# Two-layer GRU and mixture kernel: bias placement split over two steps, and the mixture's activations split by token piece

A Trainium2 kernel in raw Bass, reviewed for correctness before it was run.

## The reference

~~~python
import numpy as np
import jax
import jax.numpy as jnp
def _softmax(x, axis=-1):
    return jax.nn.softmax(x, axis=axis)
def _gelu(x):
    return jax.nn.gelu(x, approximate=True)
def _silu(x):
    return jax.nn.silu(x)
def _sigmoid(x):
    return jax.nn.sigmoid(x)
def _layernorm(x, axis=-1, eps=1e-05):
    m = jnp.mean(x, axis=axis, keepdims=True)
    v = jnp.var(x, axis=axis, keepdims=True)
    return (x - m) / jnp.sqrt(v + eps)
def _scatter_add(tgt, idx, src, axis=0):
    return tgt.at[idx].add(src)
def _segment_sum(src, seg, n):
    return jax.ops.segment_sum(src, seg, n)
kernel_name = 'mk_cond_resid_d2_seqx_r4_e79b26'
def setup_inputs(seed: int=0):
    np.random.seed(seed)
    _w = jnp.asarray
    def _rec_inputs():
        import jax
        import jax.numpy as jnp
        _rk = jax.random.key(seed)
        x = -0.0003929 + 0.9999 * jax.random.normal(jax.random.fold_in(_rk, 1), (2, 1024, 256), jnp.float32)
        _lenS = 1024 - jax.random.randint(jax.random.fold_in(_rk, 7), (2,), 0, max(1, 1024 // 4) + 1, jnp.int32)
        _lenS2 = 1024 - jax.random.randint(jax.random.fold_in(_rk, 8), (2,), 0, max(1, 1024 // 4) + 1, jnp.int32)
        cond_1024 = 0.00513981 + 1.0024 * jax.random.normal(jax.random.fold_in(_rk, 11), (2, 256), jnp.float32)
        return (x, cond_1024)
    x, cond_1024 = _rec_inputs()
    def _L0_cond_setup():
        import jax, jax.numpy as jnp
        import numpy as np
        EMBED = 256
        HID = 256
        B, T = (32, 128)
        def _gru_layer(x, Wih, Whh, bih, bhh):
            H = Whh.shape[1]
            xg = jnp.einsum('bti,gi->tbg', x, Wih) + bih
            def step(h, xt):
                hg = h @ Whh.T + bhh
                xr, xz, xn = jnp.split(xt, 3, axis=-1)
                hr, hz, hn = jnp.split(hg, 3, axis=-1)
                r = jax.nn.sigmoid(xr + hr)
                z = jax.nn.sigmoid(xz + hz)
                n = jnp.tanh(xn + r * hn)
                h_new = (1.0 - z) * n + z * h
                return (h_new, h_new)
            h0 = jnp.zeros((x.shape[0], H), dtype=x.dtype)
            _, ys = jax.lax.scan(step, h0, xg)
            return jnp.transpose(ys, (1, 0, 2))
        key = jax.random.key(seed)
        ks = jax.random.split(key, 16)
        s_in = 1.0 / np.sqrt(EMBED)
        s_h = 1.0 / np.sqrt(HID)
        return {'x': jax.random.normal(ks[0], (B, T, EMBED), jnp.float32), 'context': jax.random.normal(ks[1], (B, HID), jnp.float32), 'W_in': jax.random.uniform(ks[2], (HID, EMBED), jnp.float32, -s_in, s_in), 'b_in': jax.random.uniform(ks[3], (HID,), jnp.float32, -s_in, s_in), 'Wih0': jax.random.uniform(ks[4], (3 * HID, HID), jnp.float32, -s_h, s_h), 'Whh0': jax.random.uniform(ks[5], (3 * HID, HID), jnp.float32, -s_h, s_h), 'bih0': jax.random.uniform(ks[6], (3 * HID,), jnp.float32, -s_h, s_h), 'bhh0': jax.random.uniform(ks[7], (3 * HID,), jnp.float32, -s_h, s_h), 'Wih1': jax.random.uniform(ks[8], (3 * HID, HID), jnp.float32, -s_h, s_h), 'Whh1': jax.random.uniform(ks[9], (3 * HID, HID), jnp.float32, -s_h, s_h), 'bih1': jax.random.uniform(ks[10], (3 * HID,), jnp.float32, -s_h, s_h), 'bhh1': jax.random.uniform(ks[11], (3 * HID,), jnp.float32, -s_h, s_h), 'W_out': jax.random.uniform(ks[12], (EMBED, HID), jnp.float32, -s_h, s_h), 'b_out': jax.random.uniform(ks[13], (EMBED,), jnp.float32, -s_h, s_h), 'W_gate': jax.random.uniform(ks[14], (HID, HID), jnp.float32, -s_h, s_h), 'b_gate': jax.random.uniform(ks[15], (HID,), jnp.float32, -s_h, s_h)}
    _L0_cond_all = _L0_cond_setup()
    _L0_cond_in = {k: v for k, v in _L0_cond_all.items() if k in ('W_in', 'b_in', 'Wih0', 'Whh0', 'bih0', 'bhh0', 'Wih1', 'Whh1', 'bih1', 'bhh1', 'W_out', 'b_out', 'W_gate', 'b_gate')}
    del _L0_cond_all
    def _L1_cond_setup():
        import jax, jax.numpy as jnp
        import numpy as np
        D, HS, HE, E, K = (256, 512, 256, 8, 2)
        B, T = (4, 256)
        N_SHARED = 1
        key = jax.random.key(seed)
        ks = jax.random.split(key, 9)
        g = lambda k, shape, s: jax.random.normal(k, shape, jnp.float32) * s
        return {'x': g(ks[0], (B, T, D), 1.0), 't_emb': g(ks[1], (B, D), 1.0), 'router_W': g(ks[2], (2 * D, E), 0.01), 'router_bias': jnp.zeros((E,), jnp.float32), 'w1': g(ks[3], (D, HS), 0.02), 'w3': g(ks[4], (D, HS), 0.02), 'w2': g(ks[5], (HS, D), 0.02), 'W1e': g(ks[6], (E, D, HE), 0.02), 'W2e': g(ks[7], (E, HE, D), 0.02)}
    _L1_cond_all = _L1_cond_setup()
    _L1_cond_in = {k: v for k, v in _L1_cond_all.items() if k in ('router_W', 'router_bias', 'w1', 'w3', 'w2', 'W1e', 'W2e')}
    del _L1_cond_all
    return {'x': x, 'cond_1024': cond_1024, 'L0_cond_W_in': _L0_cond_in['W_in'], 'L0_cond_b_in': _L0_cond_in['b_in'], 'L0_cond_Wih0': _L0_cond_in['Wih0'], 'L0_cond_Whh0': _L0_cond_in['Whh0'], 'L0_cond_bih0': _L0_cond_in['bih0'], 'L0_cond_bhh0': _L0_cond_in['bhh0'], 'L0_cond_Wih1': _L0_cond_in['Wih1'], 'L0_cond_Whh1': _L0_cond_in['Whh1'], 'L0_cond_bih1': _L0_cond_in['bih1'], 'L0_cond_bhh1': _L0_cond_in['bhh1'], 'L0_cond_W_out': _L0_cond_in['W_out'], 'L0_cond_b_out': _L0_cond_in['b_out'], 'L0_cond_W_gate': _L0_cond_in['W_gate'], 'L0_cond_b_gate': _L0_cond_in['b_gate'], 'L1_cond_router_W': _L1_cond_in['router_W'], 'L1_cond_router_bias': _L1_cond_in['router_bias'], 'L1_cond_w1': _L1_cond_in['w1'], 'L1_cond_w3': _L1_cond_in['w3'], 'L1_cond_w2': _L1_cond_in['w2'], 'L1_cond_W1e': _L1_cond_in['W1e'], 'L1_cond_W2e': _L1_cond_in['W2e']}
def reference(x, cond_1024, L0_cond_W_in, L0_cond_b_in, L0_cond_Wih0, L0_cond_Whh0, L0_cond_bih0, L0_cond_bhh0, L0_cond_Wih1, L0_cond_Whh1, L0_cond_bih1, L0_cond_bhh1, L0_cond_W_out, L0_cond_b_out, L0_cond_W_gate, L0_cond_b_gate, L1_cond_router_W, L1_cond_router_bias, L1_cond_w1, L1_cond_w3, L1_cond_w2, L1_cond_W1e, L1_cond_W2e):
    import jax
    import jax.numpy as jnp
    def _L0_cond_ref(x, context, W_in, b_in, Wih0, Whh0, bih0, bhh0, Wih1, Whh1, bih1, bhh1, W_out, b_out, W_gate, b_gate):
        import jax, jax.numpy as jnp
        import numpy as np
        EMBED = 256
        HID = 256
        B, T = (32, 128)
        def _gru_layer(x, Wih, Whh, bih, bhh):
            H = Whh.shape[1]
            xg = jnp.einsum('bti,gi->tbg', x, Wih) + bih
            def step(h, xt):
                hg = h @ Whh.T + bhh
                xr, xz, xn = jnp.split(xt, 3, axis=-1)
                hr, hz, hn = jnp.split(hg, 3, axis=-1)
                r = jax.nn.sigmoid(xr + hr)
                z = jax.nn.sigmoid(xz + hz)
                n = jnp.tanh(xn + r * hn)
                h_new = (1.0 - z) * n + z * h
                return (h_new, h_new)
            h0 = jnp.zeros((x.shape[0], H), dtype=x.dtype)
            _, ys = jax.lax.scan(step, h0, xg)
            return jnp.transpose(ys, (1, 0, 2))
        ctx = context[:, None, :]
        mixed = jnp.tanh(jnp.einsum('bte,he->bth', x, W_in) + b_in + ctx)
        h1 = _gru_layer(mixed, Wih0, Whh0, bih0, bhh0)
        h2 = _gru_layer(h1, Wih1, Whh1, bih1, bhh1)
        gate = jax.nn.sigmoid(jnp.einsum('bh,gh->bg', context, W_gate) + b_gate)
        gated = gate[:, None, :] * h2 + h2
        return jnp.einsum('bth,eh->bte', gated, W_out) + b_out
    def _L1_cond_ref(x, t_emb, router_W, router_bias, w1, w3, w2, W1e, W2e):
        import jax, jax.numpy as jnp
        import numpy as np
        D, HS, HE, E, K = (256, 512, 256, 8, 2)
        B, T = (4, 256)
        N_SHARED = 1
        Bb, Tt, C = x.shape
        xf = x.reshape(-1, C)
        tf = jnp.broadcast_to(t_emb[:, None, :], (Bb, Tt, C)).reshape(-1, C)
        N = xf.shape[0]
        shared = jax.nn.silu(xf @ w1) * (xf @ w3) @ w2
        s = jax.nn.sigmoid((jnp.concatenate([xf, tf], axis=-1) @ router_W).astype(jnp.float32))
        sel_scores = s + router_bias
        _, topk_idx = jax.lax.top_k(sel_scores, K)
        s_sel = jnp.take_along_axis(s, topk_idx, axis=1)
        denom = s_sel.sum(axis=1, keepdims=True)
        gates = jnp.where(denom > 1e-09, s_sel / (denom + 1e-09), 1.0 / K).astype(x.dtype)
        combine = jnp.zeros((N, E), x.dtype).at[jnp.arange(N)[:, None], topk_idx].add(gates)
        h = jax.nn.gelu(jnp.einsum('nc,ech->enh', xf, W1e), approximate=False)
        y = jnp.einsum('enh,ehc->enc', h, W2e)
        routed = jnp.einsum('ne,enc->nc', combine, y)
        return ((shared + routed) / (N_SHARED + K)).reshape(Bb, Tt, C)
    x = x + _L0_cond_ref(x, cond_1024, L0_cond_W_in, L0_cond_b_in, L0_cond_Wih0, L0_cond_Whh0, L0_cond_bih0, L0_cond_bhh0, L0_cond_Wih1, L0_cond_Whh1, L0_cond_bih1, L0_cond_bhh1, L0_cond_W_out, L0_cond_b_out, L0_cond_W_gate, L0_cond_b_gate)
    x = x + _L1_cond_ref(x, cond_1024, L1_cond_router_W, L1_cond_router_bias, L1_cond_w1, L1_cond_w3, L1_cond_w2, L1_cond_W1e, L1_cond_W2e)
    return x
_drawn_inputs = setup_inputs
def setup_inputs(seed=0):
    import zlib
    import numpy as np
    out = dict(_drawn_inputs(seed))
    spreads = {'L1_cond_router_bias': (0.0, 0.587)}
    factors = {'L0_cond_b_in': 8.0,
     'L0_cond_bih0': 3.219,
     'L0_cond_bhh0': 8.0,
     'L0_cond_bhh1': 3.757,
     'L0_cond_W_gate': 3.904,
     'L0_cond_b_gate': 60.505,
     'L1_cond_router_W': 8.0,
     'L1_cond_w1': 7.059,
     'L1_cond_w3': 6.929,
     'L1_cond_w2': 6.919,
     'L1_cond_W1e': 4.468,
     'L1_cond_W2e': 4.341}
    for name, (base, spread) in spreads.items():
        noise = np.random.default_rng([zlib.crc32(name.encode()), seed]).standard_normal(out[name].shape)
        drawn = base * np.exp(spread * noise) if base else spread * noise
        out[name] = jnp.asarray(drawn.astype(out[name].dtype))
    for name, factor in factors.items():
        out[name] = (out[name] * factor).astype(out[name].dtype)
    return out
~~~

## The kernel before

This version passed the check below.

Parts that the change does not touch are left out, as marked.

~~~python
from contextlib import ExitStack
import concourse.bass as bass
from concourse import mybir
from concourse.alu_op_type import AluOpType as ALU
ACT = mybir.ActivationFunctionType
AX = mybir.AxisListType
F32 = mybir.dt.float32
P = 128
B, T, D = 2, 1024, 256
KT = D // P
NQ = 4
U = D // NQ
UB = U // 32
NGATE = 4
CH = 16
ROWS = CH * B
GROUPS = 6 * [8 * CH] + [7 * CH, 5 * CH, 4 * CH]
LAG = CH + 3
SHORT = 56 * CH
ELT = 4
ROW = 2 + UB * ELT
STEP = B * ROW
HS, E, HE = 512, 8, 256
TB = 512
TG = max(GROUPS) * B
SH = HS // P
UNITS = [("s", i) for i in range(SH)] + [("e", i) for i in range(E)]
def places_biases(t):
    return CH <= t < T - CH
def r_first(l, t):
    s = t + LAG * l
    return s % CH not in ((0, 4, 8, 12) if s >= SHORT else (4, 12))
def projection_pieces(l):
    return {4: 0, 12: 1} if l == 0 else {0: 0, 1: 1}
def mixing_pieces():
    free = [s for s in range(1, GROUPS[0]) if s % CH > 2]
    pieces = [(i, q, kt) for i in range(KT, KT * B * T // TB) for q in range(2) for kt in range(KT)]
    return dict(zip(free, pieces))
class Mixture:
    def __init__(self, first, steps, window):
        self.first, self.end, self.steps, self.window = first, first + steps, steps, window
        self.begin = self.end + LAG + 5
        self.sparse = window >= GROUPS[0]
        self.pieces = range(2 if steps > 5 * CH else 1)
        self.y_done = f"y{KT - 1}{self.pieces[-1]}"
        self.ops = {k: [] for k in ("pe", "act", "dve")}
        self.when, self.value, self.engine, self.signals = {}, {}, {}, {}
    def transfer(self, name, after, took):
        self.when[name], self.engine[name], self.value[name] = self.when[after] + took, "spread", 32
        self.signals[name] = after
    def add(self, engine, name, waits, issue, beside=False, even=False):
        last = self.ops[engine][-1][0] if self.ops[engine] else -1
        gap = lambda w: 2 if engine == "pe" and self.engine[w] != "pe" else 0 if engine != "pe" and self.engine[w] == "pe" else 1
        h = max([self.when[w] + gap(w) for w in waits] + [last + (0 if beside else 1)])
        while self.busy(engine, h) or even and self.sparse and h % 2:
            h += 1
        assert h < 2 * self.window, (name, h)
        done_before = [n for n, e in self.engine.items() if e == engine and self.half(n) == h // self.window]
        self.when[name], self.engine[name], self.value[name] = h, engine, len(done_before) + 1
        self.ops[engine].append((h, name, waits, issue))
    def busy(self, engine, h):
        j, part = (h // 2 + self.begin) % CH, h % 2
        if engine == "pe":
            return j in projection_pieces(part ^ 1) or part == 1 and (self.sparse or self.window > 5 * CH and j % 8 != 6)
        if engine == "act":
            return ((j - LAG) if part else j) % CH == 2 or self.sparse and part == 1
        return (j, part) in ((13, 0), (1, 1), (2, 1))
    def half(self, name):
        return self.when[self.signals.get(name, name)] // self.window
    def total(self, engine, half):
        return sum(1 for n, e in self.engine.items() if e == engine and self.half(n) == half)
    def past_half(self, engine, half):
        mine = [o for o in self.ops[engine] if o[0] // self.window == half]
        late = [k for k, o in enumerate(mine) if any(self.half(w) != half for w in o[2])]
        if late or half == 0:
            k = max(late, default=0)
            return half, k + 1, mine[k][0]
        before = [o for o in self.ops[engine] if o[0] // self.window == half - 1]
        return half - 1, len(before), before[-1][0]
    def past_slot(self, half):
        return max(max(self.past_half(k, half)[2] for k in self.ops), half * self.window) // 2
def gru_moe_kernel(nc, a, out):
    with ExitStack() as ctx:
        def sb(name, *shape):
            return ctx.enter_context(nc.sbuf_tensor(name, list(shape), F32))
        def sem(name):
            return ctx.enter_context(nc.semaphore(name))
        w_in = sb("w_in", P, KT, D)
        w_x = [sb(f"w_x{l}", P, KT, NQ, 3 * U) for l in range(2)]
        w_h = [sb(f"w_h{l}", P, KT, NQ, 3 * U) for l in range(2)]
        biases = [sb(f"biases{l}", P, NGATE * U) for l in range(2)]
        w_out = sb("w_out", P, KT, D)
        w_gate = sb("w_gate", P, KT, D)
# ... lines 94 to 122 left out
        NB = TG // 32
# ... lines 124 to 143 left out
        weights = nc.dram_tensor("weights", (E, TG), F32, kind="Internal").ap()
        banks = [ctx.enter_context(nc.psum_tensor(f"bank{i}", [P, 512], F32)) for i in range(8)]
# ... lines 146 to 168 left out
        KINDS = ("r", "pe", "turn", "for_n", "n", "for_h", "h", "pool", "bias", "x", "xn", "go")
        sets = [[{k: sem(f"s_{k}{l}_{p}") for k in KINDS} for p in range(2)] for l in range(2)]
        m_sets = [{k: sem(f"m_{k}_{p}") for k in ("pe", "dve", "act", "spread", "out", "go")} for p in range(2)]
        def numbers(semaphores):
            nums = [s.num for s in semaphores.values()]
            assert nums == list(range(nums[0], nums[0] + len(nums)))
            return range(nums[0], nums[0] + len(nums))
# ... lines 176 to 179 left out
        NTB = B * T // TB
        def load_x(sp, nb):
            sp.dma_start(x_t[:, :, nb * TB:(nb + 1) * TB], a["x_t"][:, :, nb * TB:(nb + 1) * TB]).then_inc(s_xld[nb], 16)
        def own_rows(j):
            return slice(B * j, B * j + B)
        def cell_part(ap, e):
            return ap.rearrange("p (r x) -> p r x", x=ROW)[:, :, 2 + e::ELT]
# ... lines 187 to 194 left out
        def schedule(s0, n):
            for s in range(s0, s0 + n):
                yield s, (s if s < T else None), (s - LAG if 0 <= s - LAG < T else None)
        def by_columns(pe, ps, w, x, start, stop):
            for g in range(NQ):
                strip = slice(32 * g, 32 * g + 32)
                mm = pe.matmul(ps[strip], w[:, strip], x, start=start, stop=stop, tile_position=(0, 32 * g),
                               skip_group_check=True)
# ... lines 203 to 217 left out
        def place_biases(pe, l):
            for p in range(2):
                for g in range(NQ):
                    strip = slice(32 * g, 32 * g + 32)
                    pe.matmul(sums[l][p][strip], ones[:, :], w_b[l][:, g, :], start=p == 0, stop=False,
                              tile_position=(0, 32 * g), skip_group_check=True)
                    mm = pe.matmul(r_sums[l][p][strip], ones[:, :], w_b[l][:, g, 2 * U:3 * U], start=p == 0, stop=False,
                                   tile_position=(0, 32 * g), skip_group_check=True)
            mm.then_inc(s_bps, 1)
        def project_all(pe, l, p, kt):
            for g in range(NQ):
                mm = pe.matmul(sums[l][p][32 * g:32 * g + 32, U:], stage[l][:, kt, :], w_x[l][:, kt, g, :],
                               start=False, stop=False, tile_position=(0, 32 * g), skip_group_check=True)
            return mm
        def recur(pe, l, t):
            p, j = t // CH % 2, t % CH
            s = sets[l][p]
            if j:
                pe.wait_ge(s["h"], j)
            elif t >= CH:
                pe.wait_ge(sets[l][1 - p]["h"], CH)
            if j == 0:
                pe.wait_ge(sets[l][1 - p]["xn"], 1)
            if j == CH - 1 and (l == 0 or t < T - 1):
                pe.wait_ge(s["go"], 1)
            if r_first(l, t):
                for kt in range(KT):
                    for g in range(NQ):
                        mm = pe.matmul(r_sums[l][p][32 * g:32 * g + B * (j + 1)], state_tile(l, j, kt), w_h[l][:, kt, g, 2 * U:],
                                       start=False, stop=False, tile_position=(0, 32 * g), skip_group_check=True)
                mm.then_inc(s["r"], 1)
            if j == 3 and places_biases(t):
                pe.wait_ge(s["bias"], 1)
            width = 2 * U if r_first(l, t) else 3 * U
            for kt in range(KT):
                for g in range(NQ):
                    mm = pe.matmul(sums[l][p][32 * g:32 * g + B * (j + 1), 0:width], state_tile(l, j, kt), w_h[l][:, kt, g, 0:width],
                                   start=False, stop=False, tile_position=(0, 32 * g), skip_group_check=True)
            mm.then_inc(s["pe"], 1)
        def project_at(pe, l, s, staged):
            kt = projection_pieces(l)[s % CH]
            p = s // CH % 2
            t = s if l == 0 else s - 1 - LAG
            if kt == 0:
                pe.wait_ge(sets[0][p]["pool"], staged)
                if l == 1 and s // CH == 1:
                    pe.wait_ge(s_wld[1], 16 * len(gru_loads[1]))
                if t >= CH:
                    pe.wait_ge(sets[l][p]["bias"], 1)
            if t >= 0:
                pe.wait_ge(sets[l][p]["turn"], 2 * (t % CH) + 2)
            mm = project_all(pe, l, 1 - p, kt)
            if kt == KT - 1:
                mm.then_inc(sets[l][p]["x"], 1)
        def pe_slots(pe, s0, n, base):
            for s, t0, t1 in schedule(s0, n):
                j = s % CH
                if t0 is not None:
                    recur(pe, 0, t0)
                if s in MIXING:
                    mix_input(pe, *MIXING[s])
                if j in projection_pieces(1) and CH <= s < T + CH:
                    project_at(pe, 1, s, 1)
                mixture_at(pe, "pe", s, 0, base)
                if t1 is not None:
                    recur(pe, 1, t1)
                if j in projection_pieces(0) and s < T - CH:
                    project_at(pe, 0, s, 2)
                mixture_at(pe, "pe", s, 1, base)
        def blocks(ap):
            return ap.rearrange("p (b i) -> p b i", i=32)
        def take_r(v, l, p):
            v.tensor_copy(r_sums[l][p], sums[l][p][:, 2 * U:3 * U])
        def take_n(v, l, p):
            v.transpose(n_second[l][p][:, :, :, 2].rearrange("p i b -> p b i"),
                        blocks(sums[l][p][:, 3 * U:])).then_inc(sets[l][1 - p]["xn"], 1)
        def dve_turn_r(v, l, t):
            p, j = t // CH % 2, t % CH
            s = sets[l][p]
            if r_first(l, t):
                v.wait_ge(s["r"], sum(r_first(l, i) for i in range(t - j, t + 1)))
                at = r_sums[l][p]
            else:
                v.wait_ge(s["pe"], j + 1)
                at = sums[l][p][:, 2 * U:3 * U]
            if j == CH - 1 and t < T - 1:
                v.wait_ge(s["go"], 1)
            v.transpose(r_pre[l][:].rearrange("p i b -> p b i"), blocks(at)).then_inc(s["turn"], 1)
        def dve_turn_nz(v, l, t):
            p, j = t // CH % 2, t % CH
            s = sets[l][p]
            v.wait_ge(s["pe"], j + 1)
            if j == 0:
                v.wait_ge(sets[l][1 - p]["xn"], 1)
            v.transpose(n_first[l][:, :, :, 2].rearrange("p i b -> p b i"), blocks(sums[l][p][:, 0:U])).then_inc(s["for_n"], 1)
            v.transpose(z_pre[l][:].rearrange("p i b -> p b i"), blocks(sums[l][p][:, U:2 * U])).then_inc(s["turn"], 1)
        def dve_n(v, l, t):
            p, j = t // CH % 2, t % CH
            s = sets[l][p]
            own = own_rows(j)
            v.wait_ge(s["for_n"], 2 * (j + 1))
            v.tensor_tensor_scan(n_scan[l], n_first[l][:, own].rearrange("p i b e -> p (i b e)"),
                                 n_second[l][p][:, own].rearrange("p i b e -> p (i b e)"), 0.0, ALU.mult, ALU.add)\
                .then_inc(s["n"], 1)
        def dve_h(v, l, t):
            p, j = t // CH % 2, t % CH
            s = sets[l][p]
            v.wait_ge(s["for_h"], 2 * (j + 1))
            if j == CH // 2:
                v.wait_ge(s["pool"], 1)
            v.tensor_tensor_scan(step_cells(l, (j + 1) % CH, 0), factors[l][:, 2:], step_cells(l, j), 0.0, ALU.mult, ALU.add)\
                .then_inc(s["h"], 1)
        def dve_slots(v, s0, n, base):
            for s, t0, t1 in schedule(s0, n):
                c, j = divmod(s, CH)
                p = c % 2
                if t0 is not None and r_first(0, t0):
                    dve_turn_r(v, 0, t0)
                if 0 <= s - 1 - LAG < T:
                    dve_h(v, 1, s - 1 - LAG)
                if t0 is not None and not r_first(0, t0):
                    dve_turn_r(v, 0, t0)
                if t0 is not None:
                    dve_turn_nz(v, 0, t0)
                    if j == 13 and t0 < T - CH:
                        v.wait_ge(sets[0][p]["x"], 1)
                        take_r(v, 0, 1 - p)
                    dve_n(v, 0, t0)
                    if j == 13 and t0 < T - CH:
                        take_n(v, 0, 1 - p)
                mixture_at(v, "dve", s, 0, base)
                if t0 is not None:
                    dve_h(v, 0, t0)
# ... lines 351 to 353 left out
                if CH <= s < T + CH and j == 1:
                    v.wait_ge(sets[1][p]["x"], 1)
                    take_r(v, 1, 1 - p)
                if t1 is not None:
                    dve_n(v, 1, t1)
                if CH <= s < T + CH and j == 2:
                    take_n(v, 1, 1 - p)
                mixture_at(v, "dve", s, 1, base)
        def act_r(act, l, t):
            p, j = t // CH % 2, t % CH
            s = sets[l][p]
            own = own_rows(j)
            act.wait_ge(s["turn"], 2 * j + 1)
            if j == CH - 1 and t < T - 1:
                act.wait_ge(s["go"], 1)
            act.activation(n_second[l][p][:, own, :, 0], r_pre[l][:, own], ACT.Tanh, scale=0.5).then_inc(s["for_n"], 1)
        def act_zn(act, l, t):
            p, j = t // CH % 2, t % CH
            s = sets[l][p]
            act.wait_ge(s["turn"], 2 * j + 2)
            act.activation(cell_part(factors[l][:], 2), z_pre[l][:, own_rows(j)], ACT.Tanh, scale=0.5)
            act.wait_ge(s["n"], j + 1)
            n = n_scan[l].rearrange("p (i b e) -> p i b e", i=B, e=3)[:, :, :, 2:]
            to = step_rows(l, j).rearrange("p (i x) -> p i x", x=ROW)[:, :, 2:].rearrange("p i (b e) -> p i b e", e=ELT)[:, :, :, 0::2]
            act.activation(to, n.to_broadcast([P, B, UB, 2]), ACT.Tanh).then_inc(s["for_h"], 1)
            if j == 2 and places_biases(t):
                act.activation(sums[l][1 - p], biases[l][:], ACT.Identity).then_inc(s["bias"], 1)
        def mixed_tanh(act, i, b):
            nb, m = divmod(i, KT)
            if b == 0:
                act.wait_ge(s_mps, i + 1)
            act.activation(mixed[:, m, nb * TB + b:(nb + 1) * TB:B], banks[4 + i % 3][:, b::B], ACT.Tanh,
                           bias=in_bias[:, m, b:b + 1]).then_inc(s_mix, 1)
        def act_slots(act, s0, n, base):
            for s, t0, t1 in schedule(s0, n):
                done = MIXING[s - 1][0] if s - 1 in MIXING and MIXING[s - 1][1:] == (1, KT - 1) else None
                if t0 is not None:
                    act_r(act, 0, t0)
                if t0 is not None:
                    act_zn(act, 0, t0)
                if done is not None:
                    mixed_tanh(act, done, 0)
                mixture_at(act, "act", s, 0, base)
                if t1 is not None:
                    act_r(act, 1, t1)
                    act_zn(act, 1, t1)
                if done is not None:
                    mixed_tanh(act, done, 1)
                mixture_at(act, "act", s, 1, base)
        def pool_await(pool, l, t):
            p, j = t // CH % 2, t % CH
            if j:
                pool.wait_ge(sets[l][p]["h"], j)
            elif t:
                pool.wait_ge(sets[l][1 - p]["go"], 1)
                pool.wait_ge(sets[l][1 - p]["h"], CH)
        def pool_half(pool, l, t):
            p, j = t // CH % 2, t % CH
            pool.tensor_scalar(cell_part(step_rows(l, j), 3), cell_part(step_rows(l, j), 1), 0.5, None, ALU.mult)\
                .then_inc(sets[l][p]["for_h"], 1)
        HALF = ROWS // 2
        def copy_first(pool, to, l):
            pool.tensor_copy(to[:, :, 0:HALF], held(l)[:, :, B:HALF + B])
        def copy_second(pool, to, l, done):
            pool.tensor_copy(to[:, :, HALF:ROWS - B], held(l)[:, :, HALF + B:])
            pool.tensor_copy(to[:, :, ROWS - B:], held(l)[:, :, 0:B]).then_inc(done, 1)
        def gate_history(pool, mix, piece, done):
            kt, b = divmod(piece, B)
            rows = hist[:, kt, ROWS + mix.first * B + b:ROWS + mix.end * B:B]
            gated = pool.tensor_scalar(rows, rows, gate1[:, kt, b:b + 1], None, ALU.mult)
            if piece == KT * B - 1:
                gated.then_inc(done, 1)
        def pool_slots(pool, s0, n, base):
            for s, t0, t1 in schedule(s0, n):
                c, j = divmod(s, CH)
                p = c % 2
                if s <= T and j == 0:
                    pool_await(pool, 0, s)
                    copy_second(pool, stage[1][:], 0, sets[0][p]["pool"])
                if t0 is not None:
                    if j:
# ... lines 435 to 438 left out
                    if j == 0:
                        if c % (TB // ROWS) == TB // ROWS - 1 and c < T // CH - 1:
                            pool.wait_ge(s_mix, B * KT * ((c + 1) * ROWS // TB + 1))
                        pool.tensor_copy(stage[0][:], mixed[:, :, bass.ds(base + (c + 1) * ROWS, ROWS)])\
                            .then_inc(sets[0][p]["pool"], 1)
                if t1 is not None:
                    pool_await(pool, 1, t1)
# ... lines 446 to 452 left out
                    for mix in mixtures:
                        if 0 <= t1 - mix.end < KT * B:
                            done = sets[1][mix.end // CH % 2]["pool"]
                            if t1 == mix.end:
                                pool.wait_ge(done, 1)
                            gate_history(pool, mix, t1 - mix.end, done)
                if s == T + LAG:
                    pool.wait_ge(sets[1][1]["h"], CH)
                    copy_second(pool, hist[:, :, T * B:T * B + ROWS], 1, s_hist)
                    pool.wait_ge(s_hist, 1)
                    for piece in range(KT * B):
                        gate_history(pool, mixtures[-1], piece, s_hist)
        def sp_slots(sp, s0, n, base):
            for s, t0, t1 in schedule(s0, n):
# ... lines 467 to 490 left out
                if m == mix.when["comb_t"] // 2:
                    wait_for(sp, mix, "comb_t")
                    sp.dma_start(weights[:, 0:n], comb_t[0:E, 0:n]).then_inc(spread, 16)
                if m == mix.when["comb_t"] // 2 + 1:
                    sp.wait_ge(spread, 16)
                    sp.dma_start(c_all[:, :, 0:n], weights[:, 0:n].partition_broadcast(P)).then_inc(spread, 16)
                if m == mix.when[mix.y_done] // 2:
                    wait_for(sp, mix, mix.y_done)
# ... lines 499 to 507 left out
        def wait_for(eng, mix, name):
            eng.wait_ge(m_sets[mix.half(name)][mix.engine[name]], mix.value[name])
        def mixture_at(eng, engine, s, part, base):
            mix = in_window(s)
            if mix is None:
                return
            h = (s - mix.begin) * 2 + part
            for at, name, waits, issue in mix.ops[engine]:
                if at != h:
                    continue
                for w in waits:
                    wait_for(eng, mix, w)
                half = h // mix.window
                if name == "out00" and mix is mixtures[0]:
                    eng.wait_ge(s_mld, 16 * len(late_loads))
                    eng.wait_ge(s_mix, B * NTB * KT)
                if name == "out00" and mix is not mixtures[0]:
                    eng.wait_ge(m_sets[1]["dve"], before(mix).value[before(mix).y_done])
                if name == "out00":
                    eng.wait_ge(sets[1][mix.end // CH % 2]["pool"] if mix is not mixtures[-1] else s_hist, 2)
                if mix.value[name] == mix.total(engine, half) and not (mix is mixtures[-1] and half == 1):
                    eng.wait_ge(m_sets[half]["go"], 1)
                issue(eng, mix.first * B).then_inc(m_sets[half][engine], 1)
        def product(ps, w, x, start, stop):
            if ps.shape[0] < P:
                return lambda pe, col: pe.matmul(ps, w, x, start=start, stop=stop, skip_group_check=True)
            return lambda pe, col: by_columns(pe, ps, w, x, start, stop)
        TILES = dict(x2=x2, y=y, mid=mid, score_th=score_th, scores=scores, comb_t=comb_t, c_all=c_all)
        BLOCKS = dict(by_tok=by_tok, top=top, rest=rest, equal=equal, lead=lead, mask=mask, sel=sel, denom=denom, big=big,
                      recip=recip, tie=tie, comb=comb)
        def views(n):
            cut = {k: t[..., 0:n] for k, t in TILES.items()}
            cut.update((k, t[:, :, 0:n // 32] if k == "by_tok" else t[:, 0:n // 32]) for k, t in BLOCKS.items())
            cut.update(acc=acc[:, :, 0:n], ups=[t[:, :, 0:n] for t in ups], act_t=[t[:, :, 0:n] for t in act_t], hid=[t[:, :, 0:n] for t in hid])
            return cut
        def plan(mix, x2, y, mid, score_th, scores, comb_t, c_all, by_tok, top, rest, equal, lead, mask, sel, denom, big, recip,
                 tie, comb, acc, ups, act_t, hid):
            TG = mix.steps * B
            TH, NB = TG // len(mix.pieces), TG // 32
            LAST = mix.pieces[-1]
            def tokens(q):
                return slice(TH * q, TH * q + TH)
            for m in range(KT):
                for kt in range(KT):
                    mix.add("pe", f"out{m}{kt}", (), lambda pe, col, m=m, kt=kt: by_columns(
                        pe, ups[0][:, m], feature_tile(w_out[:, kt], m), hist[:, kt, bass.ds(col + ROWS, TG)], m == kt == 0, kt == KT - 1))
            for m in range(KT):
                for q in mix.pieces:
                    mix.add("dve", f"x2{m}{q}", (f"out{KT - 1}{KT - 1}",), lambda v, col, m=m, q=q: v.scalar_tensor_tensor(
                        x2[:, m, tokens(q)], ups[0][:, m, tokens(q)], b_out[:, m:m + 1],
                        x_t[:, m, bass.ds(col + TH * q, TH)], ALU.add, ALU.add), even=True)
            for kt in range(KT):
                mix.add("pe", f"route{kt}", (f"x2{KT - 1}{LAST}",), product(ups[1][0:E, 0], w_r[:, kt], x2[:, kt], kt == 0, kt == KT - 1))
            for b in range(B):
                mix.add("act", f"score{b}", (f"route{KT - 1}",), lambda act, col, b=b: act.activation(
                    score_th[:, b::B], ups[1][0:E, 0, b::B], ACT.Tanh, bias=r_bias[:, b:b + 1], scale=0.5))
            def up(u):
                kind, i = UNITS[u]
                free = () if u == 0 else ("score1",) if u == 1 else (f"act{u - 2}_1" if UNITS[u - 2][0] == "e" else f"hid{u - 2}_{LAST}",)
                for h in range(2):
                    for kt in range(KT):
                        if kind == "s":
                            w = feature_tile((w_1, w_3)[h][:, kt], i)
                        else:
                            w = feature_tile(w_1e[:, i, kt], h)
                        mix.add("pe", f"up{u}_{h}{kt}", free if h == kt == 0 else (),
                                product(ups[u % 2][:, h], w, x2[:, kt], h == kt == 0, kt == KT - 1))
            def nonlinear(u):
                kind, i = UNITS[u]
                bank, done = ups[u % 2], f"up{u}_{1}{KT - 1}"
                read = () if u < 2 or kind == "e" and mix is mixtures[-1] else (last_hid(u - 2),)
                if kind == "s":
                    mix.add("act", f"act{u}", (done,) + read, lambda act, col: act.activation(
                        act_t[u % 2][:, 0], bank[:, 0], ACT.Tanh, scale=0.5))
                    for q in mix.pieces:
                        mix.add("dve", f"mid{u}_{q}", (f"act{u}",), lambda v, col, q=q: v.scalar_tensor_tensor(
                            mid[:, u % 2, tokens(q)], act_t[u % 2][:, 0, tokens(q)], 1.0, bank[:, 0, tokens(q)], ALU.add, ALU.mult))
                    freed = () if u < 2 else (f"down{u - 2}",)
                    for q in mix.pieces:
                        mix.add("dve", f"hid{u}_{q}", (f"mid{u}_{q}",) + freed, lambda v, col, q=q: v.scalar_tensor_tensor(
                            hid[u % 2][:, 0, tokens(q)], mid[:, u % 2, tokens(q)], 0.5, bank[:, 1, tokens(q)], ALU.mult, ALU.mult))
                else:
                    for m in range(KT) if LAST else (slice(0, KT),):
                        mix.add("act", f"act{u}_{m if LAST else KT - 1}", (done,) + read, lambda act, col, m=m: act.activation(
                            acted(u, m), bank[:, m], ACT.Gelu))
            def acted(u, m):
                if mix is not mixtures[-1]:
                    return act_t[u % 2][:, m]
                return mixed[:, m, TG * (u - SH):TG * (u - SH + 1)]
            def last_hid(u):
                return f"hid{u}_{LAST}" if UNITS[u][0] == "s" else f"hid{u}_{KT - 1}{LAST}"
            def weigh(u):
                kind, i = UNITS[u]
                if kind == "e":
                    for m in range(KT):
                        for q in mix.pieces:
                            mix.add("dve", f"hid{u}_{m}{q}", (f"act{u}_{m if LAST else KT - 1}", f"down{u - 2}") + (("spread",) if i == m == q == 0 else ()),
                                    lambda v, col, m=m, q=q: v.tensor_tensor(hid[u % 2][:, m, tokens(q)], acted(u, m)[:, tokens(q)],
                                                                             c_all[:, i, tokens(q)], ALU.mult), even=u < len(UNITS) - 2)
            def down(u):
                kind, i = UNITS[u]
                tiles = [w_2[:, i]] if kind == "s" else [w_2e[:, i, kt] for kt in range(KT)]
                for k, w in enumerate(tiles):
                    for m in range(KT):
                        last = k == len(tiles) - 1 and m == KT - 1
                        name = f"down{u}" if last else f"down{u}_{k}{m}"
                        mix.add("pe", name, (last_hid(u),) if k == m == 0 else (),
                                product(acc[:, m], feature_tile(w, m), hid[u % 2][:, k], u == k == m == 0, u == len(UNITS) - 1 and last))
            per_expert = [32, NB, E]
            biased = by_tok[:, 1, :, 0:E]
            in_order = order[:].unsqueeze(1).to_broadcast(per_expert)
            each = lambda t: t[:].unsqueeze(2).to_broadcast(per_expert)
            flat = lambda t: t.rearrange("p n e -> p (n e)")
            def leader(k, after, values, chosen):
                return [
                    (f"top{k}", after, lambda v, col: v.tensor_reduce(top[:], values, AX.X, ALU.max)),
                    (f"equal{k}", f"top{k}", lambda v, col: v.tensor_tensor(equal[:], values, each(top), ALU.is_equal)),
                    (f"place{k}", f"equal{k}", lambda v, col: v.tensor_tensor(equal[:], equal[:], in_order, ALU.mult)),
                    (f"lead{k}", f"place{k}", lambda v, col: v.tensor_reduce(lead[:], equal[:], AX.X, ALU.max)),
                    (f"chosen{k}", f"lead{k}", lambda v, col: v.tensor_tensor(chosen[:], equal[:], each(lead), ALU.is_equal)),
                ]
            ROUTE = [
                ("s", "score1", lambda v, col: v.tensor_scalar(scores[0:E, 0], score_th[:], 0.5, 0.5, ALU.mult, ALU.add)),
                ("s_bias", "s", lambda v, col: v.tensor_scalar(scores[0:E, 1], scores[0:E, 0], b_r[:, 0:1], None, ALU.add)),
                ("tok0", "s", lambda v, col: v.transpose(flat(by_tok[:, 0]), scores[:, 0])),
                ("tok1", "s_bias", lambda v, col: v.transpose(flat(by_tok[:, 1]), scores[:, 1])),
                *leader(1, "tok1", biased, mask),
                ("rest", "chosen1", lambda v, col: v.scalar_tensor_tensor(rest[:], mask[:], -1e30, biased, ALU.mult, ALU.add)),
                *leader(2, "rest", rest[:], sel),
                ("mask", "chosen2", lambda v, col: v.tensor_tensor(mask[:], mask[:], sel[:], ALU.add)),
                ("sel", "mask", lambda v, col: v.tensor_tensor(sel[:], mask[:], by_tok[:, 0, :, 0:E], ALU.mult)),
                ("denom", "sel", lambda v, col: v.tensor_reduce(denom[:], sel[:], AX.X, ALU.add)),
                ("big", "denom", lambda v, col: v.tensor_scalar(big[:], denom[:], 1e-9, None, ALU.is_gt)),
                ("dplus", "denom", lambda v, col: v.tensor_scalar(denom[:], denom[:], 1e-9, None, ALU.add)),
                ("recip", "dplus", lambda v, col: v.reciprocal(recip[:], denom[:])),
                ("tie", "big", lambda v, col: v.tensor_scalar(tie[:], big[:], -0.5, 0.5, ALU.mult, ALU.add)),
                ("scale", "recip", lambda v, col: v.tensor_tensor(recip[:], recip[:], big[:], ALU.mult)),
                ("w_tie", "tie", lambda v, col: v.tensor_tensor(mask[:], mask[:], tie[:].unsqueeze(2).to_broadcast(per_expert), ALU.mult)),
                ("w_sel", "scale", lambda v, col: v.tensor_tensor(sel[:], sel[:], recip[:].unsqueeze(2).to_broadcast(per_expert), ALU.mult)),
                ("comb", "w_sel", lambda v, col: v.tensor_tensor(comb[:, :, 0:E], sel[:], mask[:], ALU.add)),
                ("comb_t", "comb", lambda v, col: v.transpose(comb_t[0:32], flat(comb[:]))),
            ]
            def route(n):
                for name, after, issue in ROUTE[:n]:
                    mix.add("dve", name, (after,), issue)
                del ROUTE[:n]
            for u in range(SH):
# ... lines 655 to 658 left out
                if u >= 2:
                    down(u - 2)
            nonlinear(SH - 1)
            route(len(ROUTE))
            down(SH - 2)
            down(SH - 1)
            mix.transfer("spread", "comb_t", 12)
            if mix is mixtures[-1]:
                for u in range(SH, len(UNITS)):
                    up(u)
                    nonlinear(u)
                for u in range(SH, len(UNITS)):
                    weigh(u)
                    down(u)
# ... lines 673 to 690 left out
        MIXING = mixing_pieces()
        END = mixtures[-1].begin + mixtures[-1].window
# ... lines 693 to 695 left out
        NSET = 9
# ... lines 697 to 715 left out
        def _(pe):
            pe.wait_ge(s_ld, 16 * len(first_loads))
            for m in range(KT):
                for kt in range(KT):
# ... lines 720 to 732 left out
            pe.wait_ge(s_bsb, 1)
            pe.wait_ge(s_wld[0], 16 * len(gru_loads[0]))
            pe.wait_ge(s_stg, 1)
            for kt in range(KT):
# ... lines 737 to 740 left out
        def _(v):
# ... lines 742 to 753 left out
            last.then_inc(s_set, 1)
            v.wait_ge(s_ld, 16 * len(first_loads))
            v.tensor_scalar(b_gate_half[:], b_gate[:], 0.5, None, ALU.mult)
            for b in range(B):
# ... lines 758 to 766 left out
            v.wait_ge(s_gate, KT + 1)
            v.tensor_scalar(gate1[:], gate_th[:], 0.5, 1.5, ALU.mult, ALU.add).then_inc(s_bias, 1)
            for l in range(2):
                v.wait_ge(s_bps, l + 1)
                v.tensor_copy(biases[l][:], sums[l][0]).then_inc(s_bsb, 1)
            v.wait_ge(s_x0, 1)
            take_r(v, 0, 0)
# ... lines 774 to 776 left out
        def _(act):
            act.wait_ge(s_bias, 1)
            act.wait_ge(s_cps, 1)
            for m in range(KT):
                act.activation(gate_th[:, m, :], banks[0][:, B * m:B * m + B], ACT.Tanh, bias=b_gate_half[:, m:m + 1], scale=0.5)\
                   .then_inc(s_gate, 1)
            act.activation(r_bias[:], banks[1][0:E, 0:B], ACT.Identity, scale=0.5).then_inc(s_gate, 1)
            for i in range(KT):
                for b in range(B):
# ... lines 786 to 807 left out
def kernel(**inputs):
# ... lines 809 to 812 left out
    R, Z, N = 0, 1, 2
# ... lines 814 to 833 left out
    a = {k: nc.dram_tensor(f"in_{k}", v.shape, F32, kind="ExternalInput").ap() for k, v in arrays.items()}
    out = nc.dram_tensor("out_y", (P, KT, T * B), F32, kind="ExternalOutput").ap()
# ... lines 836 to 840 left out
~~~

## The change

The kernel interleaves a two-layer GRU recurrence with mixture work placed in the idle slots of each engine. The change shortens the longest ScalarE instructions between recurrent steps. The bias write for the next chunk becomes two half-width writes at steps 1 and 2, each with its own PE wait. The mixture's Tanh and Gelu activations are issued per token piece, so VectorE can start on a piece as soon as that piece is activated.

~~~diff
--- before.py
+++ after.py
@@ -16,8 +16,9 @@
 ROWS = CH * B
 GROUPS = 6 * [8 * CH] + [7 * CH, 5 * CH, 4 * CH]
 LAG = CH + 3
 SHORT = 56 * CH
+BIAS_STEPS = {1: 2, 2: 3}
 ELT = 4
 ROW = 2 + UB * ELT
 STEP = B * ROW
 HS, E, HE = 512, 8, 256
@@ -62,9 +63,9 @@
         j, part = (h // 2 + self.begin) % CH, h % 2
         if engine == "pe":
             return j in projection_pieces(part ^ 1) or part == 1 and (self.sparse or self.window > 5 * CH and j % 8 != 6)
         if engine == "act":
-            return ((j - LAG) if part else j) % CH == 2 or self.sparse and part == 1
+            return ((j - LAG) if part else j) % CH in BIAS_STEPS or self.sparse and part == 1
         return (j, part) in ((13, 0), (1, 1), (2, 1))
     def half(self, name):
         return self.when[self.signals.get(name, name)] // self.window
     def total(self, engine, half):
@@ -245,10 +246,10 @@
                     for g in range(NQ):
                         mm = pe.matmul(r_sums[l][p][32 * g:32 * g + B * (j + 1)], state_tile(l, j, kt), w_h[l][:, kt, g, 2 * U:],
                                        start=False, stop=False, tile_position=(0, 32 * g), skip_group_check=True)
                 mm.then_inc(s["r"], 1)
-            if j == 3 and places_biases(t):
-                pe.wait_ge(s["bias"], 1)
+            if j in BIAS_STEPS.values() and places_biases(t):
+                pe.wait_ge(s["bias"], [*BIAS_STEPS.values()].index(j) + 1)
             width = 2 * U if r_first(l, t) else 3 * U
             for kt in range(KT):
                 for g in range(NQ):
                     mm = pe.matmul(sums[l][p][32 * g:32 * g + B * (j + 1), 0:width], state_tile(l, j, kt), w_h[l][:, kt, g, 0:width],
@@ -262,9 +263,9 @@
                 pe.wait_ge(sets[0][p]["pool"], staged)
                 if l == 1 and s // CH == 1:
                     pe.wait_ge(s_wld[1], 16 * len(gru_loads[1]))
                 if t >= CH:
-                    pe.wait_ge(sets[l][p]["bias"], 1)
+                    pe.wait_ge(sets[l][p]["bias"], len(BIAS_STEPS))
             if t >= 0:
                 pe.wait_ge(sets[l][p]["turn"], 2 * (t % CH) + 2)
             mm = project_all(pe, l, 1 - p, kt)
             if kt == KT - 1:
@@ -375,10 +376,11 @@
             act.wait_ge(s["n"], j + 1)
             n = n_scan[l].rearrange("p (i b e) -> p i b e", i=B, e=3)[:, :, :, 2:]
             to = step_rows(l, j).rearrange("p (i x) -> p i x", x=ROW)[:, :, 2:].rearrange("p i (b e) -> p i b e", e=ELT)[:, :, :, 0::2]
             act.activation(to, n.to_broadcast([P, B, UB, 2]), ACT.Tanh).then_inc(s["for_h"], 1)
-            if j == 2 and places_biases(t):
-                act.activation(sums[l][1 - p], biases[l][:], ACT.Identity).then_inc(s["bias"], 1)
+            if j in BIAS_STEPS and places_biases(t):
+                half = slice(2 * U * (j - 1), 2 * U * j)
+                act.activation(sums[l][1 - p][:, half], biases[l][:, half], ACT.Identity).then_inc(s["bias"], 1)
         def mixed_tanh(act, i, b):
             nb, m = divmod(i, KT)
             if b == 0:
                 act.wait_ge(s_mps, i + 1)
@@ -562,9 +564,9 @@
                 mix.add("act", f"score{b}", (f"route{KT - 1}",), lambda act, col, b=b: act.activation(
                     score_th[:, b::B], ups[1][0:E, 0, b::B], ACT.Tanh, bias=r_bias[:, b:b + 1], scale=0.5))
             def up(u):
                 kind, i = UNITS[u]
-                free = () if u == 0 else ("score1",) if u == 1 else (f"act{u - 2}_1" if UNITS[u - 2][0] == "e" else f"hid{u - 2}_{LAST}",)
+                free = () if u == 0 else ("score1",) if u == 1 else (f"act{u - 2}_{KT - 1}{LAST}" if UNITS[u - 2][0] == "e" else f"hid{u - 2}_{LAST}",)
                 for h in range(2):
                     for kt in range(KT):
                         if kind == "s":
                             w = feature_tile((w_1, w_3)[h][:, kt], i)
@@ -576,21 +578,23 @@
                 kind, i = UNITS[u]
                 bank, done = ups[u % 2], f"up{u}_{1}{KT - 1}"
                 read = () if u < 2 or kind == "e" and mix is mixtures[-1] else (last_hid(u - 2),)
                 if kind == "s":
-                    mix.add("act", f"act{u}", (done,) + read, lambda act, col: act.activation(
-                        act_t[u % 2][:, 0], bank[:, 0], ACT.Tanh, scale=0.5))
                     for q in mix.pieces:
-                        mix.add("dve", f"mid{u}_{q}", (f"act{u}",), lambda v, col, q=q: v.scalar_tensor_tensor(
+                        mix.add("act", f"act{u}_{q}", (done,) + read, lambda act, col, q=q: act.activation(
+                            act_t[u % 2][:, 0, tokens(q)], bank[:, 0, tokens(q)], ACT.Tanh, scale=0.5))
+                    for q in mix.pieces:
+                        mix.add("dve", f"mid{u}_{q}", (f"act{u}_{q}",), lambda v, col, q=q: v.scalar_tensor_tensor(
                             mid[:, u % 2, tokens(q)], act_t[u % 2][:, 0, tokens(q)], 1.0, bank[:, 0, tokens(q)], ALU.add, ALU.mult))
                     freed = () if u < 2 else (f"down{u - 2}",)
                     for q in mix.pieces:
                         mix.add("dve", f"hid{u}_{q}", (f"mid{u}_{q}",) + freed, lambda v, col, q=q: v.scalar_tensor_tensor(
                             hid[u % 2][:, 0, tokens(q)], mid[:, u % 2, tokens(q)], 0.5, bank[:, 1, tokens(q)], ALU.mult, ALU.mult))
                 else:
-                    for m in range(KT) if LAST else (slice(0, KT),):
-                        mix.add("act", f"act{u}_{m if LAST else KT - 1}", (done,) + read, lambda act, col, m=m: act.activation(
-                            acted(u, m), bank[:, m], ACT.Gelu))
+                    for m in range(KT):
+                        for q in mix.pieces:
+                            mix.add("act", f"act{u}_{m}{q}", (done,) + read, lambda act, col, m=m, q=q: act.activation(
+                                acted(u, m)[:, tokens(q)], bank[:, m, tokens(q)], ACT.Gelu))
             def acted(u, m):
                 if mix is not mixtures[-1]:
                     return act_t[u % 2][:, m]
                 return mixed[:, m, TG * (u - SH):TG * (u - SH + 1)]
@@ -600,9 +604,9 @@
                 kind, i = UNITS[u]
                 if kind == "e":
                     for m in range(KT):
                         for q in mix.pieces:
-                            mix.add("dve", f"hid{u}_{m}{q}", (f"act{u}_{m if LAST else KT - 1}", f"down{u - 2}") + (("spread",) if i == m == q == 0 else ()),
+                            mix.add("dve", f"hid{u}_{m}{q}", (f"act{u}_{m}{q}", f"down{u - 2}") + (("spread",) if i == m == q == 0 else ()),
                                     lambda v, col, m=m, q=q: v.tensor_tensor(hid[u % 2][:, m, tokens(q)], acted(u, m)[:, tokens(q)],
                                                                              c_all[:, i, tokens(q)], ALU.mult), even=u < len(UNITS) - 2)
             def down(u):
                 kind, i = UNITS[u]
~~~

## The check

The check is the build for the chip, then a run in the instruction-level simulator with its race detector on. The run must end, and the outputs must be finite and agree with the reference within bounds. The ways it can end:

A. it passes
B. a data race: two accesses to the same memory (SBUF, PSUM or DRAM) that nothing orders, a PSUM bank conflict among them
C. a semaphore race: a wait that different increments can meet, or an increment or clear that is not ordered with a wait and can change what the wait sees
D. deadlock or hang: instructions wait on each other for ever, whether the build finds the cycle, the simulator stops, or the run times out
E. NaN or inf turns up in an output or on the way
F. wrong values: finite, but they differ from the reference by more than the check allows
G. a read of memory that was never written or still holds another tile's data, or an access out of bounds
H. the build refuses the kernel: no space, an operand or instruction that the hardware rules do not allow, or a check of the builder such as low-precision accumulation
I. the chip stops the program with an error

## The review, before the run

**Bias halves.**
- `BIAS_STEPS = {1: 2, 2: 3}` gives columns 0:128 at j=1 and 128:256 at j=2, so all 256 columns are covered once.
- `bias` rises to 2 per chunk. PE waits for 1 at j=2 and 2 at j=3, and the projection waits for `len(BIAS_STEPS)` = 2. Both increments come from ScalarE in order, and the set's clear is fenced by `go` at j=15 as before.
- `place_biases` uses `start=p == 0`, which suggests that `sums[l][0]` and `sums[l][1]` share a bank. The write must therefore avoid PE and VectorE on the other half too.
- ScalarE has waited for `turn` 2j+2 and `n` j+1, so VectorE's reads of step j are over. PE's next write to `sums` follows the `bias` wait.
- `r_first` is true at j=2 and j=3 in both layers (s%16 is 2, 3 and 5, 6), so the early r product and its transpose use `r_sums`. This is safe.
- The old chunk's last reads of `sums[l][1-p]` are ordered before j=1 through `h`, `pe` and `turn`.
- Projections come at j=4 and 12 (layer 0) and about j=13 and 14 (layer 1), after both halves.

**Names, shapes and reuse.**
- `act{u}_{KT-1}{LAST}` is the last expert activation in ScalarE order, so `up(u+2)` is safe.
- `weigh` and `mid` use the new names. `act_t` reuse still waits for `last_hid(u-2)`, and `hid` reuse for `down{u-2}`.
- With one piece, `tokens(0)` is the whole group, and the lambdas bind `m` and `q`.

**Schedule fit.**
- ScalarE work rises to 2+8+32 = 42 ops with two pieces, against 112 allowed slots in a sparse 128-step window.
- An expert's four acts at H, H+2, H+4, H+6 still meet hids at H+2 to H+8, the same finish as before, except for the last two experts, whose hids are not held to even half-slots. The dense case matches too (acts H to H+3, hids H+1 to H+4). The assert on `2 * self.window` looks unlikely to fire.

**Least trusted: the shared units' PSUM bank.**
- `bank = ups[u % 2]` holds KT*TG = 512 fp32, one whole bank. Before, one `act{u}` read it and both `mid` ops waited for that, so ScalarE was finished with the bank before VectorE read it.
- Now `mid{u}_0` waits only for `act{u}_0`. It reads `bank[:, 0, tokens(0)]` while `act{u}_1` may be reading `bank[:, 0, tokens(1)]`: same bank, same partitions, two engines.
- The columns differ, but the Trainium skill's page "PSUM — Partial Sum Buffer" counts a ScalarE read against a VectorE read of one bank and quadrant as a collision.

Slot order may still separate the two ops.
- In a sparse window ScalarE uses only part 0: act_0 at H, mid_0 at H+1, act_1 at H+2. The next `act_r` waits for a `turn` that VectorE issues after mid_0, so they are ordered when VectorE has no backlog.
- A window below 128 steps is not sparse. `self.window > 5 * CH` implies such a window with groups above 80 steps, hence two pieces. There act_1 goes to H+1 by `last + 1`, and mid_0 also goes to H+1 by its gap of 1.
- Within one slot VectorE runs `dve_n`, mid_0, `dve_h`. ScalarE waits for `n`, runs its Tanh, then act_1. Of ScalarE's work, `dve_h` waits only for the Tanh, which precedes act_1, and the next `turn` comes after mid_0. No semaphore orders mid_0 against act_1.
- Unit 0 shows this clearly, because no routing work appears to delay VectorE there.
- Expert units are safe, since VectorE reads their activations from SBUF. One-piece groups are safe too.

The values would be right in a simulator without bank checks, so the outcome depends on the detector counting two reads as a bank conflict.

Chances: A 0.35, B 0.54, C 0.02, D 0.03, E 0.005, F 0.01, G 0.01, H 0.03, I 0.005.

Forecast: B

## The result

The version failed with a data race.

~~~text
PsumBankConflict: PSUM bank conflict (core 0): Activation READ(bank5) and the earlier DVE READ(bank5) both use PSUM bank 5, partitions 0-31, and nothing orders them: the earlier instruction is DVE instruction #1773 and engine Activation is only synchronized with DVE instructions through #1772. Two engines may not access one 2048-byte PSUM bank within the same 32-partition quadrant at the same time, reads included and whether or not their bytes overlap (here partitions 0-127 on DVE and 0-127 on Activation): the bank is one single-ported RAM per partition and the hardware does not arbitrate. On trn2 the NEFF runs to completion and NRT reports TRAINIUM_NC_ERROR_TYPE_PSUM_COLLISION (NRT_EXEC_COMPLETED_WITH_ERR, code 1004), a colliding read can return corrupted data and a colliding Activation or DVE write is mostly dropped; measured for every pairing of a PE write, an Activation read or write and a DVE read or write in one block, clean across quadrants and across banks. Order the two with a semaphore wait, or put them on different banks. (neuron-cc's scheduler fences such pairs, in a pass concourse does not run; Tile serializes the accesses to each PSUM bank.)
Prior Instruction I-42639 : DVE TensorScalarPtr wait:S[m_act_0]>=7 out=[dt.float32@mid_set:[[512, 128], [1, 128]]] in=[dt.float32@act_t0_set:[[512, 128], [1, 128]], 1, dt.float32@bank5_set:[[512, 128], [1, 128]]] op0=AluOpType.add reverse0=False op1=AluOpType.mult reverse1=False apply_transpose=False is_tensor_scalar_addr=False is_scalar_tensor_tensor=True is_tensor_tensor_scan=False negate_second_output=False  update:S[m_dve_0]++1
Current Instruction I-62468 : ACT Activation wait:S[m_dve_0]>=11 out=[dt.float32@act_t0_set+128:[[512, 128], [1, 128]]] in=[dt.float32@bank5_set+128:[[512, 128], [1, 128]], 0, 0.5, 0] func=ActivationFunctionType.Tanh  update:S[m_act_0]++1
~~~

## The repair

A later version passed the same check. Against the failing version:

~~~diff
--- before.py
+++ after.py
@@ -577,41 +577,41 @@
             def nonlinear(u):
                 kind, i = UNITS[u]
                 bank, done = ups[u % 2], f"up{u}_{1}{KT - 1}"
                 read = () if u < 2 or kind == "e" and mix is mixtures[-1] else (last_hid(u - 2),)
                 if kind == "s":
                     for q in mix.pieces:
                         mix.add("act", f"act{u}_{q}", (done,) + read, lambda act, col, q=q: act.activation(
                             act_t[u % 2][:, 0, tokens(q)], bank[:, 0, tokens(q)], ACT.Tanh, scale=0.5))
                     for q in mix.pieces:
-                        mix.add("dve", f"mid{u}_{q}", (f"act{u}_{q}",), lambda v, col, q=q: v.scalar_tensor_tensor(
+                        mix.add("dve", f"mid{u}_{q}", (f"act{u}_{LAST}",), lambda v, col, q=q: v.scalar_tensor_tensor(
                             mid[:, u % 2, tokens(q)], act_t[u % 2][:, 0, tokens(q)], 1.0, bank[:, 0, tokens(q)], ALU.add, ALU.mult))
                     freed = () if u < 2 else (f"down{u - 2}",)
                     for q in mix.pieces:
                         mix.add("dve", f"hid{u}_{q}", (f"mid{u}_{q}",) + freed, lambda v, col, q=q: v.scalar_tensor_tensor(
                             hid[u % 2][:, 0, tokens(q)], mid[:, u % 2, tokens(q)], 0.5, bank[:, 1, tokens(q)], ALU.mult, ALU.mult))
                 else:
-                    for m in range(KT):
+                    for m in range(KT) if LAST else (slice(0, KT),):
                         for q in mix.pieces:
-                            mix.add("act", f"act{u}_{m}{q}", (done,) + read, lambda act, col, m=m, q=q: act.activation(
-                                acted(u, m)[:, tokens(q)], bank[:, m, tokens(q)], ACT.Gelu))
+                            mix.add("act", f"act{u}_{m if LAST else KT - 1}{q}", (done,) + read, lambda act, col, m=m, q=q: act.activation(
+                                acted(u, m)[..., tokens(q)], bank[:, m, tokens(q)], ACT.Gelu))
             def acted(u, m):
                 if mix is not mixtures[-1]:
                     return act_t[u % 2][:, m]
                 return mixed[:, m, TG * (u - SH):TG * (u - SH + 1)]
             def last_hid(u):
                 return f"hid{u}_{LAST}" if UNITS[u][0] == "s" else f"hid{u}_{KT - 1}{LAST}"
             def weigh(u):
                 kind, i = UNITS[u]
                 if kind == "e":
                     for m in range(KT):
                         for q in mix.pieces:
-                            mix.add("dve", f"hid{u}_{m}{q}", (f"act{u}_{m}{q}", f"down{u - 2}") + (("spread",) if i == m == q == 0 else ()),
+                            mix.add("dve", f"hid{u}_{m}{q}", (f"act{u}_{m if LAST else KT - 1}{q}", f"down{u - 2}") + (("spread",) if i == m == q == 0 else ()),
                                     lambda v, col, m=m, q=q: v.tensor_tensor(hid[u % 2][:, m, tokens(q)], acted(u, m)[:, tokens(q)],
                                                                              c_all[:, i, tokens(q)], ALU.mult), even=u < len(UNITS) - 2)
             def down(u):
                 kind, i = UNITS[u]
                 tiles = [w_2[:, i]] if kind == "s" else [w_2e[:, i, kt] for kt in range(KT)]
                 for k, w in enumerate(tiles):
                     for m in range(KT):
                         last = k == len(tiles) - 1 and m == KT - 1
                         name = f"down{u}" if last else f"down{u}_{k}{m}"
~~~

## Which parts matter

Each of these was run through the same check:

- only the part of the repair at lines 586 to 586 (from `mix.add("dve", f"mid{u}_{q}", (f"act{u}_{q}",), lambda v, col, q=q: v.`) of the failing version: passed the check
- only the part of the repair at lines 608 to 608 (from `mix.add("dve", f"hid{u}_{m}{q}", (f"act{u}_{m}{q}", f"down{u - 2}") + `) of the failing version: failed with a data race, as before

## Why

**The fault.** `ups[u % 2]` is one PSUM bank, read by ScalarE (`act`) and VectorE (`mid`, `hid`) for each shared unit. Before the change, a single `act{u}` read all of `bank[:, 0]` and every `mid{u}_q` waited for it. The change splits the Tanh by piece and makes `mid` wait for its own piece only:

`mix.add("dve", f"mid{u}_{q}", (f"act{u}_{q}",), ...`

So `mid{u}_0` may read `bank[:, 0, tokens(0)]` while `act{u}_1` reads `bank[:, 0, tokens(1)]`. The bytes differ, but the bank and partitions are the same, and neither op waits for the other.

**Reading the message.**
- The prior instruction reads `act_t0_set` and `bank5_set` at offset 0, 128 columns. The current one is the Tanh on `bank5_set+128`. These are pieces 0 and 1 of a 256-column group, so the group has 128 steps and `u` is even.
- The prior one waits for `m_act_0>=7`. ScalarE's ops in order are two scores, two for unit 0, two for unit 1, then `act2_0`: number 7. Unit 0 could reach at most 3. The pair is therefore `mid2_0` and `act2_1`.
- The current one's `m_dve_0>=11` fits `read`, that is `last_hid(0)`. It protects the reuse of `act_t0` and says nothing about `mid2_0`, which is later on VectorE.
- ScalarE is synchronized through DVE #1772, the instruction just before `mid2_0`. In the window of a 128-step group, VectorE issues `dve_n` directly before `mixture_at`, except in half-slots that `busy` closes to it. ScalarE waits for that `dve_n` in `act_zn` (`act.wait_ge(s["n"], j + 1)`) and then runs its mixture op. So both ops fell in the same half-slot, after their last common ordering point.

At least two schedules give that. In a window that is not sparse, `act_1` and `mid_0` both land one half-slot after `act_0` if nothing delays either. In a sparse window, `act_1` comes two half-slots after `act_0`, and a VectorE backlog of one puts `mid_0` beside it. The windows and the earlier calls that place routing work are left out. A report for unit 2 rather than unit 0 leans towards the second, but does not settle it.

**The repair.** Line 586 is the cure: `mid{u}_q` now waits for `act{u}_{LAST}`. ScalarE runs its ops in order, so this value means that both pieces have finished reading. `hid` follows `mid`, so within a shared unit VectorE reads the bank only after ScalarE's Tanh is done. It is a real ordering and hides nothing from the check. That line alone passed.

Line 608 alone failed as before. Together with the other expert-unit lines (`slice(0, KT)`, the names with `m if LAST else KT - 1`, `acted(u, m)[..., tokens(q)]`) it merges an expert's two activations into one for groups of a single piece. VectorE's `weigh` reads expert activations from SBUF and never from `ups`, so these lines do not bear on the race. The run of line 586 alone also shows that they are not needed.

The bias split raised no complaint in the runs that pass.

## On a chip

Yes, if the two reads overlap in time. The Trainium skill's page "PSUM — Partial Sum Buffer" counts ScalarE and VectorE reads of one bank and quadrant as a collision even at disjoint columns: the run ends with status 1004 and the reads mostly return wrong data. The tool message also names code 1004 and says that a colliding read can return corrupted data; how often the two would overlap in this kernel is shown by nothing here.

## The review in hindsight

The review was right. The deciding step was "`mid{u}_0` waits only for `act{u}_0`. It reads `bank[:, 0, tokens(0)]` while `act{u}_1` may be reading `bank[:, 0, tokens(1)]`", followed by the walk through one half-slot: ScalarE waits for `n`, and nothing later orders `act_1` against `mid_0`. The message's "through #1772" is that same point.

There are three small flaws. It said "Unit 0 shows this clearly", while the reported pair is unit 2, where VectorE backlog can matter. It inferred two pieces from `self.window > 5 * CH`, though `Mixture` takes `steps` and `window` separately and only `steps` decides `pieces`. It also left A at 0.35 and wrote that "the outcome depends on the detector counting two reads as a bank conflict"; the page it had just cited counts reads against reads, and the check as stated includes PSUM bank conflicts.

## What to carry to other kernels

When one engine's pass over a PSUM bank is split into pieces, recheck every consumer on another engine that also reads the bank. Waiting for its own piece satisfies the data dependency but not the rule per bank and quadrant, which covers two reads of disjoint columns. Check whether the consumer waits for the last piece or the pieces lie in different banks, and whether any other access to the bank is left unordered. Slots in a static schedule do not by themselves order two engines; look for a chain of semaphore waits that leads from the one instruction to the other.
